# A change to a kernel

A Trainium2 kernel in raw Bass. Each change is traced through the code before it is run; then its result is given, and at the end why.

## The inputs

From the reference program:

~~~python
kernel_name = 'mk_metaformer_d1_conv_nchw512_r2_c18b30'
~~~

The reference program's inputs, by name, type and shape:

~~~text
x: float32 [8, 256, 32, 32]
L0_conv_qkv_w: float32 [768, 256, 1, 1]
L0_conv_agg_dw_w: float32 [768, 1, 5, 5]
L0_conv_agg_pw_w: float32 [768, 8, 1, 1]
L0_conv_proj_w: float32 [256, 512, 1, 1]
L0_conv_bn_gamma: float32 [256]
L0_conv_bn_beta: float32 [256]
L0_conv_bn_mean: float32 [256]
L0_conv_bn_var: float32 [256]
L0_ffn_router_w: float32 [11, 256]
L0_ffn_W1: float32 [6, 256, 341]
L0_ffn_b1: float32 [6, 341]
L0_ffn_W2: float32 [6, 341, 256]
L0_ffn_b2: float32 [6, 256]
~~~

## The kernel

This version passes the check below. Parts that the changes do not touch are left out, as marked.

~~~python
import numpy as np
from contextlib import ExitStack
import concourse.bass as bass
from concourse import mybir
F32 = mybir.dt.float32
F16 = mybir.dt.float16
U32 = mybir.dt.uint32
ALU = mybir.AluOpType
ACT = mybir.ActivationFunctionType
AX_X = mybir.AxisListType.X
P = 128
B, C, HH, WW = 8, 256, 32, 32
T = HH * WW
CT = C // P
QKV = 3 * C
QT = QKV // P
DIM = 8
TAPS = 5
E, F = 6, 341
FT = (E * F + P - 1) // P
NP_ = 11
CH = 512
NCH = T // CH
TT = T // P
HG = P // DIM
RD = P + HG
WB = 2
GB = 4
LAG = 3
X_SCALE, W_SCALE, G_SCALE = 256.0, 64.0, 16.0
LN_C_EPS, LN_T_EPS, ATT_EPS, BN_EPS = 1e-6, 1e-5, 1e-15, 1e-5
CENTER = (TAPS // 2) * TAPS + TAPS // 2
LAST_TAP = CENTER + 1
BASE_TAPS = [CENTER + TAPS, CENTER - TAPS, CENTER - 1, CENTER + 2 * TAPS, CENTER - 2 * TAPS, CENTER - 2]
PAIRS = (1, 2, 0)
def base_taps(s, m):
    return (0 if m in (2, 3) else len(BASE_TAPS)) if s == 0 else 3
def tap_order(s, pair):
    skip = BASE_TAPS[:base_taps(s, 2 * pair)] + [CENTER, LAST_TAP]
    return [CENTER] + [t for t in range(TAPS * TAPS) if t not in skip] + [LAST_TAP, None]
def tap_ops(s):
    return [(pair, tap, m) for pair in PAIRS for tap in tap_order(s, pair) for m in (2 * pair, 2 * pair + 1)]
def schedule():
    o = []
    waiting = []
    stream = [(s, f) for s in range(B) for f in range(NCH * FT)]
    todo = list(stream)
    given = set()
    def give(it):
        o.append(it)
        given.add(it)
    def second(k):
        s, n = stream[k]
        give(("second", s, n))
        if n % FT == FT - 1:
            give(("final", s, n // FT))
    def fill(k, s):
        for _ in range(k):
            if not todo or todo[0][0] > s:
                return
            i = len(stream) - len(todo)
            n = todo.pop(0)
            assert ("low", n[0], 1) in given
            give(("ffn",) + n)
            if i > 0:
                assert ("exp", stream[i - 1][0]) in given
                give(("gsplit",) + stream[i - 1])
            if i >= LAG:
                second(i - LAG)
    def based(items, n=1):
        for it in items:
            give(it)
            for b in waiting[:n]:
                give(b)
            del waiting[:n]
    def rest():
        for b in waiting:
            give(b)
        waiting.clear()
    def qkv(s, a, n=1):
        for m in (a, a + 1):
            based([("qkv", s, m, c) for c in range(NCH)], n)
            waiting.extend(("base", s, m, i) for i in range(base_taps(s, m)))
    def agg(s, a, n=1):
        based([("agg", s, m, c) for m in (a, a + 1) for c in range(NCH)], n)
    for j in range(-1, B + 2):
        d, c, a = 0 <= j < B, 1 <= j <= B, 0 <= j + 1 < B
        old, new = j - 2, j - 1
        n = 3 if j == 0 else 1
        if c:
            agg(new, 0)
            fill(1, old)
            for t in range(TT):
                based([("att", new, 1, t)])
                if t % 2:
                    fill(1, old)
            give(("scale", new, 1))
        if d:
            qkv(j, 0, n)
        if c:
            fill(1, old)
            based([("back", new, 1, ch, g) for ch in range(NCH) for g in range(2)])
            fill(1, old)
            based([("proj", new, ch, m) for ch in range(NCH) for m in range(CT)])
            give(("squares", new, 1))
            give(("sums", new, 1))
        if d:
            give(("relu_q", j))
            for t in range(TT):
                based([("tok", j, t)], n)
                if t % 2:
                    fill(1, old)
        if c:
            based([("stats", new, 1, 0)])
            give(("rnorm", new, 1))
            fill(2, old)
            based([("rbc", new, 1, ch) for ch in range(NCH)])
            give(("apply", new, 1))
            fill(2, old)
            give(("high", new, 1))
            give(("low", new, 1))
        if d:
            based([("kv", j, 0, g) for g in range(2)], n)
            give(("mask", j, 0))
        if c:
            based([("logits", new)])
        fill(NCH * FT, old)
        if a:
            give(("squares", j + 1, 0))
            give(("sums", j + 1, 0))
        if j == -1:
            give(("weights", 0))
        if c:
            give(("exp", new))
        fill(2, new)
        if a:
            based([("stats", j + 1, 0, i) for i in range(2)])
            give(("rnorm", j + 1, 0))
            fill(2, new)
            based([("rbc", j + 1, 0, ch) for ch in range(NCH)])
            give(("apply", j + 1, 0))
        if j == -1:
            give(("weights", 1))
        if d:
            for t in range(TT):
                based([("att", j, 0, t)], n)
                if t % 2:
                    fill(1, new)
            give(("scale", j, 0))
        if a:
            give(("high", j + 1, 0))
            give(("low", j + 1, 0))
        fill(2, new)
        if d:
            based([("back", j, 0, ch, g) for ch in range(NCH) for g in range(2)], n)
            rest()
            agg(j, 2)
            fill(1, new)
        if a:
            qkv(j + 1, 2)
            fill(1, new)
        if d:
            agg(j, 4)
            fill(1, new)
        if a:
            qkv(j + 1, 4)
            fill(1, new)
        if d:
            based([("kv", j, 1, g) for g in range(2)])
            give(("mask", j, 1))
        rest()
    k = len(stream)
    assert not todo
    give(("gsplit",) + stream[-1])
    for i in range(k - LAG, k):
        second(i)
    return o
ORDER = schedule()
BANKED = ("qkv", "agg", "kv", "stats", "rbc", "att", "back", "proj", "tok", "logits", "ffn")
FILL = {it: n for n, it in enumerate([it for it in ORDER if it[0] in BANKED])}
BASE_NO = {it[1:]: n + 1 for n, it in enumerate([it for it in ORDER if it[0] == "base"])}
def taps_before(s, pair):
    done = sum(len(tap_ops(i)) for i in range(s))
    return done + sum(2 * len(tap_order(s, p)) for p in PAIRS[:PAIRS.index(pair)])
def taps_done(s, pair):
    return taps_before(s, pair) + 2 * len(tap_order(s, pair))
def norm_before():
    runs = [(it[1], it[2]) for it in ORDER if it[0] == "squares"]
    return dict(zip(runs[1:], runs))
def sum_b_before():
    users, prev, table = {}, {}, {}
    for it in ORDER:
        if it[0] == "proj":
            prev, slots = dict(users), [it[3]]
        elif it[0] == "final":
            prev, slots = dict(users), range(CT)
        else:
            continue
        for m in slots:
            table[it[:2] + (it[2], m, it[0])] = prev.get(m)
            users[m] = (it[0], it[1], it[2])
    return table
NORM_BEFORE = norm_before()
SUM_B_BEFORE = sum_b_before()
def build(nc, x, w_qkv, w_dw, w_pw, w_proj, bn, bn_rows, w_router, w1, b1, w2, b2, parts, out):
    with ExitStack() as ctx:
        def sb(name, shape, dt=F32):
            return ctx.enter_context(nc.sbuf_tensor(name, shape, dt))
        def sem(name):
            return ctx.enter_context(nc.semaphore(name))
# ... lines 211 to 228 left out
        xa = sb("xa", [P, CT, T])
        nrm = sb("nrm", [P, CT, T])
        xh, xl = (sb(n, [P, CT, T], F16) for n in ("xh", "xl"))
        yrs = [sb(f"yr{i}", [P, CT, T]) for i in range(2)]
        ths, tls = ([sb(f"{n}{i}", [P, CT, T], F16) for i in range(2)] for n in ("th", "tl"))
        rb = sb("rb", [P, T])
        qkvs = sb("qkvs", [P, QT, T])
        dwo = sb("dwo", [P, QT, T])
        qr = sb("qr", [P, 2, T])
        kt = sb("kt", [P, TT, 2, P])
# ... lines 239 to 243 left out
        den = sb("den", [P, TT, 2, HG])
        sum_b = sb("sum_b", [P, 2, CH])
        hb = sb("hb", [P, GB, CH])
# ... lines 247 to 250 left out
        us = sb("us", [P, CT])
# ... lines 252 to 261 left out
        ewg = [sb(f"ewg{i}", [P, FT + E]) for i in range(2)]
# ... lines 263 to 267 left out
        dacc = ctx.enter_context(nc.psum_tensor("dacc", [P, 2, T], F32))
        acc = ctx.enter_context(nc.psum_tensor("acc", [P, CT, CH], F32))
        wbk = [ctx.enter_context(nc.psum_tensor(f"wbk{i}", [P, CH], F32)) for i in range(WB)]
# ... lines 271 to 274 left out
        x_loaded = sem("x_loaded")
# ... lines 276 to 292 left out
        bank_drained = sem("bank_drained")
        squared = [sem(f"squared{i}") for i in range(2)]
# ... lines 295 to 297 left out
        normed = [sem(f"normed{i}") for i in range(2)]
        high_made = [sem(f"high_made{i}") for i in range(2)]
        low_made = [sem(f"low_made{i}") for i in range(2)]
# ... lines 301 to 304 left out
        rden_made = [sem(f"rden_made{i}") for i in range(2)]
        att_scaled = [sem(f"att_scaled{i}") for i in range(2)]
        q_relued = sem("q_relued")
        y_made = sem("y_made")
        max_made = sem("max_made")
        exp_made = sem("exp_made")
        route = sem("route")
        g_high = sem("g_high")
        g_scaled = sem("g_scaled")
# ... lines 314 to 318 left out
        pool_gate = sem("pool_gate")
        dve_gate = sem("dve_gate")
        NB = CT * NCH
        ROUTE = 13
        block = ctx.enter_context(nc.Block())
        def drained(it):
            return FILL[it] + 1
        def clip(tap):
            dy, dx = tap // TAPS - TAPS // 2, tap % TAPS - TAPS // 2
            oy, iy, ny = max(0, -dy), max(0, dy), HH - abs(dy)
            ox, ix, nx = max(0, -dx), max(0, dx), WW - abs(dx)
            return (slice(oy, oy + ny), slice(ox, ox + nx)), (slice(iy, iy + ny), slice(ix, ix + nx))
        @block.sync
        def _(sp):
            sp.dma_start(wqr, w_qkv.rearrange("(k p) n -> p k n", p=P)).then_inc(wq_loaded, 16)
            sp.dma_start(xa[:], x[0].rearrange("(k p) n -> p k n", p=P)).then_inc(x_loaded, 16)
            sp.dma_start(w1r, w1.rearrange("(k p) n -> p k n", p=P)).then_inc(w1_loaded, 16)
            sp.dma_start(rws[:], w_router.rearrange("(k p) n -> p k n", p=P)).then_inc(w1_loaded, 16)
            sp.dma_start(bnc[:], bn).then_inc(bn_loaded, 16)
            for i in range(2):
                sp.dma_start(bnr[:, i, :], bn_rows[i:i + 1, :].to_broadcast([P, C])).then_inc(bn_loaded, 16)
            sp.dma_start(wp[:], w_proj.rearrange("(k p) n -> p k n", p=P)).then_inc(bn_loaded, 16)
            for i in range(2):
# ... lines 342 to 350 left out
            for i in range(2):
                sp.dma_start(yrs[i][:], x[i].rearrange("(k p) n -> p k n", p=P)).then_inc(yr_loaded, 16)
            for it in ORDER:
                if it[0] == "apply" and it[2] == 0 and it[1] + 1 < B:
                    s = it[1]
                    sp.wait_ge(normed[0], s * 2 + 2)
                    sp.dma_start(xa[:], x[s + 1].rearrange("(k p) n -> p k n", p=P)).then_inc(x_loaded, 16)
                elif it[0] == "final":
                    s, c = it[1:]
                    yr = yrs[s % 2]
                    sp.wait_ge(out_made, s * NB + (c + 1) * CT)
                    sp.dma_start(out[s, :, c * CH:(c + 1) * CH].rearrange("(k p) n -> p k n", p=P),
                                 yr[:, :, c * CH:(c + 1) * CH]).then_inc(out_stored, 16)
                    if c == NCH - 1 and s + 2 < B:
                        sp.wait_ge(out_stored, (s + 1) * (16 * NCH))
                        sp.dma_start(yr[:], x[s + 2].rearrange("(k p) n -> p k n", p=P)).then_inc(yr_loaded, 16)
            sp.wait_ge(out_stored, B * NCH * 16)
        @block.tensor
        def _(pe):
# ... lines 370 to 386 left out
            def split_product(dst, wh, wl, dh, dl, m, c):
                parts = [(w, d, k) for w, d in ((wh, dh), (wh, dl), (wl, dh)) for k in range(CT)]
                for i, (w, d, k) in enumerate(parts):
                    last = nc.tensor.matmul(dst, w[:, k, m * P:(m + 1) * P], d[:, k, c * CH:(c + 1) * CH],
                                            start=(i == 0), stop=(i == len(parts) - 1))
                return last
            def second(s, f):
                c, t = f // FT, f % FT
                pe.wait_ge(g_low, s * (NCH * FT) + (f + 1))
                for m in range(CT):
                    if t == 0 and s + c > 0:
                        pe.wait_ge(acc_drained, (s * NCH + c - 1) * CT + (m + 1))
                    for i, (w, d) in enumerate(((w2h, gh), (w2h, gl), (w2l, gh))):
                        last = nc.tensor.matmul(acc[:, m, :], w[:, t, m * P:(m + 1) * P], d[:, f % GB, :],
                                                start=(t == 0 and i == 0), stop=(t == FT - 1 and i == 2),
                                                skip_group_check=True)
                if t == FT - 1:
                    last.then_inc(summed_up, 1)
# ... lines 405 to 499 left out
        def _(act):
            act.wait_ge(consts_made, 1)
            def sum_b_free(it, m):
                prev = SUM_B_BEFORE[it[:2] + (it[2], m, it[0])]
                if prev:
                    act.wait_ge(y_made if prev[0] == "proj" else out_made, prev[1] * NB + prev[2] * CT + m + 1)
            for it in ORDER:
                what, s = it[:2]
                if what == "weights":
# ... lines 509 to 514 left out
                    else:
                        act.wait_ge(w1_centred, 4)
                        nc.scalar.activation(w1h[:], w1r, ACT.Copy, scale=W_SCALE).then_inc(w_high, 1)
                        act.wait_ge(w2_loaded, 32)
                        for i in range(2):
                            nc.scalar.activation(w2h[:, i * (FT // 2):(i + 1) * (FT // 2)], w2r[i], ACT.Copy,
                                                 scale=W_SCALE).then_inc(w_high, 1)
                    continue
                if what == "base":
# ... lines 524 to 526 left out
                    if i == 0:
                        if s == 0:
                            act.wait_ge(weights_ready, 1)
                        act.wait_ge(bank_drained, drained(("qkv", s, m, NCH - 1)))
                        (oy, ox), (iy, ix) = clip(BASE_TAPS[0])
                        d3 = dwo[:, m, :].rearrange("p (y x) -> p y x", x=WW)
                        ins = nc.scalar.activation(d3[:, oy, :], x3[:, iy, :], ACT.Copy, scale=w)
                    else:
                        if BASE_NO[s, m, i] > 2:
                            act.wait_ge(tap_added, BASE_NO[s, m, i] - 2)
                        ins = nc.scalar.activation(tapb[:, i % 2, :], qkvs[:, m, :], ACT.Copy, scale=w)
                    ins.then_inc(tap_scaled, 1)
                    continue
                if what == "high":
                    L = it[2]
                    for m in range(CT):
                        act.wait_ge(normed[L], s * 2 + (m + 1))
                        if L == 0:
                            nc.scalar.activation(xh[:, m, :], nrm[:, m, :], ACT.Copy).then_inc(high_made[0], 1)
                        else:
                            nc.scalar.activation(ths[s % 2][:, m, :], nrm[:, m, :], ACT.Copy,
                                                 accum_out=us[:, m:m + 1]).then_inc(high_made[1], 1)
                    continue
                if what == "gsplit":
                    f = it[2]
                    if f == 0:
                        act.wait_ge(route, s * ROUTE + ROUTE)
                    act.wait_ge(bank_drained, drained(("ffn", s, f)))
                    w = ewg[s % 2][:, f % FT:f % FT + 1]
                    nc.scalar.activation(gh[:, f % GB, :], hb[:, f % GB, :], ACT.Copy, scale=w).then_inc(g_high, 1)
                    continue
                if what == "squares":
                    L = it[2]
                    if L == 0:
                        act.wait_ge(x_loaded, s * 16 + 16)
                    else:
                        act.wait_ge(y_made, s * NB + NB)
                    if (s, L) in NORM_BEFORE:
                        ps, pL = NORM_BEFORE[s, L]
                        act.wait_ge(low_made[pL], ps * 2 + 2)
                    for m in range(CT):
                        nc.scalar.activation(nrm[:, m, :], (xa, yrs[s % 2])[L][:, m, :], ACT.Square
                                             ).then_inc(squared[L], 1)
                    continue
                if what == "relu_q":
                    act.wait_ge(bank_drained, drained(("qkv", s, 1, NCH - 1)))
                    for g in range(2):
                        nc.scalar.activation(qr[:, g, :], qkvs[:, g, :], ACT.Relu).then_inc(q_relued, 1)
                    continue
                if what == "exp":
                    act.wait_ge(max_made, s + 1)
                    nc.scalar.activation(ex[:, 0:NP_], lg[:, 0:NP_], ACT.Exp, bias=rt[:, 0:1],
                                         accum_out=rt[:, 1:2]).then_inc(exp_made, 1)
                    nc.scalar.activation(rt[:, 2:4], mx[:, 0:2], ACT.Exp, bias=rt[:, 0:1]).then_inc(exp_made, 1)
                    continue
                if what == "final":
                    c = it[2]
                    act.wait_ge(summed_up, s * NCH + (c + 1))
                    for m in range(CT):
                        sum_b_free(it, m)
# ... lines 587 to 592 left out
                n = FILL[it]
                act.wait_ge(bank_filled, n + 1)
                b = wbk[n % WB]
                if what == "qkv":
                    m, c = it[2:]
                    if c == 0 and m % 2 == 0 and s > 0:
                        act.wait_ge(taps, taps_done(s - 1, m // 2))
                        if m == 0:
                            act.wait_ge(q_relued, s * 2)
                    last = nc.scalar.activation(qkvs[:, m, c * CH:(c + 1) * CH], b[:], ACT.Copy,
                                                scale=1.0 / (X_SCALE * W_SCALE))
# ... lines 604 to 648 left out
        def _(pool):
            chain = [0]
            def after(ins):
                chain[0] += 1
                ins.then_inc(setup_pool, 1)
                pool.wait_ge(setup_pool, chain[0])
# ... lines 655 to 671 left out
            def norm_sums(s, L):
                src = (xa, yrs[s % 2])[L]
                if L == 0:
                    pool.wait_ge(x_loaded, s * 16 + 16)
                else:
                    pool.wait_ge(y_made, s * NB + NB)
                nc.gpsimd.tensor_tensor(rb[:, :], src[:, 0, :], src[:, 1, :], ALU.add).then_inc(summed[L], 1)
                pool.wait_ge(squared[L], s * 2 + 2)
                nc.gpsimd.tensor_tensor(nrm[:, 0, :], nrm[:, 0, :], nrm[:, 1, :], ALU.add).then_inc(summed[L], 1)
            def norm_scale(s, L):
                pool.wait_ge(bank_drained, drained(("stats", s, L, 1 - L)))
                m, q = st[L][:, 0, :], st[L][:, 1, :]
                nc.gpsimd.tensor_tensor(sv[L][:, 0, :], m, m, ALU.mult).then_inc(ln_chain[L], 1)
                pool.wait_ge(ln_chain[L], s * 4 + 1)
                nc.gpsimd.tensor_tensor(sv[L][:, 1, :], q, sv[L][:, 0, :], ALU.subtract).then_inc(ln_chain[L], 1)
                pool.wait_ge(ln_chain[L], s * 4 + 2)
                pool.sem_inc(pool_gate, 1)
                nc.gpsimd.tensor_scalar(sv[L][:, 2, :], sv[L][:, 1, :], 1.0, (LN_C_EPS, LN_T_EPS)[L], ALU.mult, ALU.add
                                        ).then_inc(ln_chain[L], 1)
                pool.wait_ge(ln_chain[L], s * 4 + 3)
                nc.gpsimd.tensor_tensor(sv[L][:, 3, :], sv[L][:, 2, :], mhalf[:], ALU.pow).then_inc(ln_chain[L], 1)
                pool.wait_ge(ln_chain[L], s * 4 + 4)
                nc.gpsimd.tensor_tensor(rb[:].rearrange("p (t n) -> p t n", n=P),
                                        ident[:].unsqueeze(1).to_broadcast([P, TT, P]),
                                        sv[L][:, 3, :].unsqueeze(2).to_broadcast([P, TT, P]),
                                        ALU.mult).then_inc(diag_made[L], 1)
            def norm_apply(s, L):
                src = (xa, yrs[s % 2])[L]
                pool.wait_ge(bank_drained, drained(("rbc", s, L, NCH - 1)))
                for m in range(CT):
                    nc.gpsimd.tensor_tensor(nrm[:, m, :], src[:, m, :], rb[:, :], ALU.mult).then_inc(normed[L], 1)
            def lows(s, L):
                high, low = ((xh, xl), (ths[s % 2], tls[s % 2]))[L]
                for m in range(CT):
                    pool.wait_ge(high_made[L], s * 2 + (m + 1))
                    nc.gpsimd.tensor_tensor(low[:, m, :], nrm[:, m, :], high[:, m, :], ALU.subtract
                                            ).then_inc(low_made[L], 1)
            def mask_kv(s, h):
                pool.wait_ge(bank_drained, drained(("kv", s, h, 1)))
                pool.sem_inc(pool_gate, 1)
                for g in range(2):
                    nc.gpsimd.tensor_tensor(kvm[:, g, 0:P], kvr[:, g, 0:P], blk[:], ALU.mult).then_inc(kvm_made[h], 1)
                    nc.gpsimd.tensor_scalar(kvm[:, g, P:RD], hm[:], kvr[:, g, P:P + 1], 0.0, ALU.mult, ALU.add
                                            ).then_inc(kvm_made[h], 1)
            def scale_att(s, h):
                for c in range(NCH):
                    pool.wait_ge(rden_made[h], s * 2 + (c + 1))
                    tl = slice(c * (CH // P), (c + 1) * (CH // P))
                    v = kt[:, tl].rearrange("p t g (h i) -> p (t g h) i", i=DIM)
                    r = den[:, tl].rearrange("p t g h -> p (t g h)").unsqueeze(2).to_broadcast([P, CH // P * 2 * HG, DIM])
                    nc.gpsimd.tensor_tensor(v, v, r, ALU.mult).then_inc(att_scaled[h], 1)
            for it in ORDER:
                what, s = it[:2]
                if what == "sums":
                    norm_sums(s, it[2])
                elif what == "base":
                    m, i = it[2:]
                    no = BASE_NO[s, m, i]
                    pool.wait_ge(tap_scaled, no)
                    d3 = dwo[:, m, :].rearrange("p (y x) -> p y x", x=WW)
                    if i == 0:
                        pool.sem_inc(pool_gate, 1)
                        ins = nc.gpsimd.memset(d3[:, HH - 1:HH, :], 0.0)
                    else:
                        pool.wait_ge(tap_added, no - 1)
                        (oy, ox), (iy, ix) = clip(BASE_TAPS[i])
                        t3 = tapb[:, i % 2, :].rearrange("p (y x) -> p y x", x=WW)
                        ins = nc.gpsimd.tensor_tensor(d3[:, oy, ox], d3[:, oy, ox], t3[:, iy, ix], ALU.add)
                    ins.then_inc(tap_added, 1)
                elif what == "low":
                    lows(s, it[2])
                elif what == "rnorm":
                    norm_scale(s, it[2])
                elif what == "apply":
                    norm_apply(s, it[2])
                elif what == "mask":
                    mask_kv(s, it[2])
                elif what == "scale":
                    scale_att(s, it[2])
                elif what == "proj":
                    c, m = it[2:]
                    if c == 0 and m == 0:
                        pool.wait_ge(yr_loaded, s * 16 + 16)
                    pool.wait_ge(bank_drained, drained(it))
                    v = yrs[s % 2][:, m, c * CH:(c + 1) * CH]
                    nc.gpsimd.tensor_tensor(v, v, sum_b[:, m, :], ALU.add).then_inc(y_made, 1)
                elif what == "final":
                    c = it[2]
                    for m in range(CT):
                        pool.wait_ge(acc_drained, s * NB + (c * CT + m + 1))
                        v = yrs[s % 2][:, m, c * CH:(c + 1) * CH]
                        nc.gpsimd.tensor_tensor(v, v, sum_b[:, m, :], ALU.add).then_inc(out_made, 1)
                elif what == "gsplit":
                    f = it[2]
                    no = s * (NCH * FT) + (f + 1)
                    pool.wait_ge(g_high, no)
                    pool.sem_inc(pool_gate, 1)
                    nc.gpsimd.tensor_scalar(hb[:, f % GB, :], hb[:, f % GB, :], ewg[s % 2][:, f % FT:f % FT + 1],
                                            0.0, ALU.mult, ALU.add).then_inc(g_scaled, 1)
                    pool.wait_ge(g_scaled, no)
                    nc.gpsimd.tensor_tensor(gl[:, f % GB, :], hb[:, f % GB, :], gh[:, f % GB, :], ALU.subtract
                                            ).then_inc(g_low, 1)
        @block.vector
        def _(dve):
            dve.wait_ge(q_means, 1)
            for k in range(CT):
                nc.vector.tensor_tensor(wqr[:, k, 0:CH], wqr[:, k, 0:CH], wbk[0][:], ALU.subtract).then_inc(q_centred, 1)
                nc.vector.tensor_tensor(wqr[:, k, CH:QKV], wqr[:, k, CH:QKV], wbk[1][:, 0:QKV - CH], ALU.subtract
                                        ).then_inc(q_centred, 1)
            dve.wait_ge(bn_loaded, 64)
            nc.vector.tensor_scalar(bnr[:, 1, :], bnr[:, 1, :], BN_EPS, None, ALU.add).then_inc(setup_dve, 1)
            nc.vector.tensor_scalar(bnc[:, 3, :], bnc[:, 3, :], BN_EPS, None, ALU.add).then_inc(setup_dve, 1)
            dve.wait_ge(q_high, 1)
            nc.vector.scalar_tensor_tensor(out=wql[:], in0=wqr, scalar=W_SCALE, in1=wqh[:],
                                           op0=ALU.mult, op1=ALU.subtract).then_inc(q_split, 1)
            dve.wait_ge(w1_means, 1)
            for k in range(CT):
# ... lines 789 to 795 left out
            dve.wait_ge(setup_dve, 4)
            nc.vector.tensor_tensor(bnr[:, 0, :], bnr[:, 0, :], bnr[:, 1, :], ALU.mult).then_inc(setup_dve, 1)
            nc.vector.tensor_tensor(bnc[:, 0, :], bnc[:, 0, :], bnc[:, 3, :], ALU.mult).then_inc(setup_dve, 1)
            dve.wait_ge(setup_dve, 6)
            nc.vector.tensor_tensor(bnc[:, 2, :], bnc[:, 2, :], bnc[:, 0, :], ALU.mult).then_inc(setup_dve, 1)
# ... lines 801 to 818 left out
            def rden_task(s, h, c):
                dve.wait_ge(bank_drained, drained(("att", s, h, (c + 1) * (CH // P) - 1)))
                tl = slice(c * (CH // P), (c + 1) * (CH // P))
                nc.vector.reciprocal(den[:, tl], den[:, tl]).then_inc(rden_made[h], 1)
            def max_task(s):
                dve.wait_ge(bank_drained, drained(("logits", s)))
                dve.sem_inc(dve_gate, 1)
                nc.vector.max(mx[:], lg[:]).then_inc(route, 1)
                dve.wait_ge(route, s * ROUTE + 1)
                dve.sem_inc(dve_gate, 1)
                nc.vector.max_index(ix[:], mx[:], lg[:]).then_inc(route, 1)
                nc.vector.tensor_scalar(rt[:, 0:1], mx[:, 0:1], -1.0, None, ALU.mult).then_inc(max_made, 1)
            def route_task(j):
                dve.wait_ge(exp_made, j * 2 + 2)
                nc.vector.reciprocal(rt[:, 4:5], rt[:, 1:2]).then_inc(route, 1)
                dve.wait_ge(route, j * ROUTE + 3)
                nc.vector.tensor_scalar(rt[:, 6:8], rt[:, 2:4], rt[:, 4:5], None, ALU.mult, ALU.add,
                                        accum_out=rt[:, 8:9]).then_inc(route, 1)
                nc.vector.tensor_copy(rt[:, 12:14], ix[:, 0:2]).then_inc(route, 1)
                dve.wait_ge(route, j * ROUTE + 5)
                nc.vector.reciprocal(rt[:, 9:10], rt[:, 8:9]).then_inc(route, 1)
                dve.wait_ge(route, j * ROUTE + 6)
                nc.vector.tensor_scalar(rt[:, 10:12], rt[:, 6:8], rt[:, 9:10], None, ALU.mult).then_inc(route, 1)
                dve.wait_ge(route, j * ROUTE + 7)
                for i in range(2):
                    ins = nc.vector.tensor_scalar(wsel[:, i, :], iota11[:], rt[:, 12 + i:13 + i], rt[:, 10 + i:11 + i],
                                                  ALU.is_equal, ALU.mult)
                ins.then_inc(route, 1)
                dve.wait_ge(route, j * ROUTE + 8)
                nc.vector.tensor_tensor(wsel[:, 0, :], wsel[:, 0, :], wsel[:, 1, :], ALU.add).then_inc(route, 1)
                dve.wait_ge(route, j * ROUTE + 9)
            def ew_task(j, par):
                nc.vector.tensor_tensor(ewt[:], pws[:], wsel[:, 0, :].unsqueeze(1).to_broadcast([P, FT + E, NP_]),
                                        ALU.mult).then_inc(ew_chain, 1)
                dve.wait_ge(ew_chain, j * 2 + 1)
                nc.vector.reduce_sum(ewr[:], ewt[:], axis=AX_X).then_inc(ew_chain, 1)
                dve.wait_ge(ew_chain, j * 2 + 2)
                nc.vector.scalar_tensor_tensor(out=ews[par][:], in0=ewr[:], scalar=1e-6, in1=ewr[:],
                                               op0=ALU.is_gt, op1=ALU.mult).then_inc(route, 1)
                dve.wait_ge(route, j * ROUTE + 10)
                nc.vector.tensor_tensor(obt[:], b2s[:], ews[par][:, FT:FT + E].unsqueeze(1).to_broadcast([P, CT, E]),
                                        ALU.mult).then_inc(route, 1)
                dve.wait_ge(route, j * ROUTE + 11)
                nc.vector.reduce_sum(obs[par][:], obt[:], axis=AX_X).then_inc(route, 1)
                dve.wait_ge(route, j * ROUTE + 12)
                nc.vector.tensor_scalar(ewg[par][:], ews[par][:], G_SCALE, None, ALU.mult).then_inc(route, 1)
            def small_task(what, s):
                if what[0] == "rden":
                    rden_task(s, what[1], what[2])
                elif what[0] == "max":
                    max_task(s)
                else:
                    route_task(s)
                    ew_task(s, s % 2)
            OF_LAST = {14: ("rden", 1, 0), 20: ("rden", 1, 1), 74: ("max",), 84: ("route",)}
            OF_THIS = {94: ("rden", 0, 0), 100: ("rden", 0, 1)}
            for s in range(B + 1):
                if s == B:
                    for n in sorted(OF_LAST):
                        small_task(OF_LAST[n], s - 1)
                    continue
                for n, (pair, tap, m) in enumerate(tap_ops(s)):
# ... lines 881 to 888 left out
                    if no > 1:
                        dve.wait_ge(taps, no - 1)
                    if tap is None:
                        ins = nc.vector.tensor_copy(o3[:, :, WW - 1:WW], a3[:, :, WW - 1:WW])
                    elif tap == CENTER:
                        w = dww[:, m, tap:tap + 1]
                        if base_taps(s, m):
                            dve.wait_ge(tap_added, BASE_NO[s, m, base_taps(s, m) - 1])
                            ins = nc.vector.scalar_tensor_tensor(out=dacc[:, m % 2, :], in0=qkvs[:, m, :], scalar=w,
                                                                 in1=dwo[:, m, :], op0=ALU.mult, op1=ALU.add)
                        else:
                            dve.wait_ge(bank_drained, drained(("qkv", s, m, NCH - 1)))
                            ins = nc.vector.tensor_scalar(dacc[:, m % 2, :], qkvs[:, m, :], w, None, ALU.mult)
                    else:
# ... lines 903 to 923 left out
def kernel(x, L0_conv_qkv_w, L0_conv_agg_dw_w, L0_conv_agg_pw_w, L0_conv_proj_w, L0_conv_bn_gamma, L0_conv_bn_beta,
# ... lines 925 to 927 left out
    def by_part(a):
        a = np.asarray(a)
        return a.reshape(C // DIM, 3, DIM, -1).transpose(1, 0, 2, 3).reshape(QKV, -1)
# ... lines 931 to 955 left out
    args = [nc.dram_tensor(n, a.shape, F32, kind="ExternalInput").ap() for n, a in arrays.items()]
    out = nc.dram_tensor("out", (B, C, T), F32, kind="ExternalOutput").ap()
# ... lines 958 to 961 left out
~~~

## The check

Each version is built for the chip and then run in the instruction-level simulator with its race detector on. The run must end, and the outputs must be finite and agree with the reference within bounds. A version can fail by a data race, a semaphore race, a deadlock, NaN or inf, wrong values, a read of memory that it has not written, or a refusal by the build. The simulator fills memory that was never written with NaN and refuses most reads of bytes that still belong to an earlier tile.

## Change 1, to the kernel above

~~~diff
--- before.py
+++ after.py
@@ -42,141 +42,179 @@
     return [(pair, tap, m) for pair in PAIRS for tap in tap_order(s, pair) for m in (2 * pair, 2 * pair + 1)]
 def schedule():
     o = []
+    given = set()
     waiting = []
     stream = [(s, f) for s in range(B) for f in range(NCH * FT)]
     todo = list(stream)
-    given = set()
-    def give(it):
-        o.append(it)
-        given.add(it)
+    def give(*items, n=1):
+        for it in items:
+            o.append(it)
+            given.add(it)
+            if it[0] in BANKED and n > 1:
+                base(n)
+    def base(n):
+        o.extend(waiting[:n])
+        del waiting[:n]
+    def rest():
+        base(len(waiting))
+    def add_base(s, a):
+        waiting.extend(("base", s, m, i) for m in (a, a + 1) for i in range(base_taps(s, m)))
     def second(k):
         s, n = stream[k]
         give(("second", s, n))
         if n % FT == FT - 1:
             give(("final", s, n // FT))
-    def fill(k, s):
+    def fill(k):
         for _ in range(k):
-            if not todo or todo[0][0] > s:
-                return
-            i = len(stream) - len(todo)
-            n = todo.pop(0)
-            assert ("low", n[0], 1) in given
-            give(("ffn",) + n)
-            if i > 0:
-                assert ("exp", stream[i - 1][0]) in given
-                give(("gsplit",) + stream[i - 1])
-            if i >= LAG:
-                second(i - LAG)
-    def based(items, n=1):
-        for it in items:
-            give(it)
-            for b in waiting[:n]:
-                give(b)
-            del waiting[:n]
-    def rest():
-        for b in waiting:
-            give(b)
-        waiting.clear()
-    def qkv(s, a, n=1):
-        for m in (a, a + 1):
-            based([("qkv", s, m, c) for c in range(NCH)], n)
-            waiting.extend(("base", s, m, i) for i in range(base_taps(s, m)))
-    def agg(s, a, n=1):
-        based([("agg", s, m, c) for m in (a, a + 1) for c in range(NCH)], n)
-    for j in range(-1, B + 2):
-        d, c, a = 0 <= j < B, 1 <= j <= B, 0 <= j + 1 < B
-        old, new = j - 2, j - 1
+            if todo and ("exp", todo[0][0]) in given:
+                i = len(stream) - len(todo)
+                give(("ffn",) + todo.pop(0))
+                if i > 0:
+                    give(("gsplit",) + stream[i - 1])
+                if i >= LAG:
+                    second(i - LAG)
+            base(1)
+    def left(s):
+        return sum(it[0] == s for it in todo)
+    def qkv(s, m):
+        return [("qkv", s, m, ch) for ch in range(NCH)]
+    def agg(s, m):
+        return [("agg", s, m, ch) for ch in range(NCH)]
+    def norm_in(s):
+        return [[("squares", s, 0, 0)], [("squares", s, 0, 1), ("sums", s, 0)],
+                [("stats", s, 0, 0)], [("stats", s, 0, 1), ("rnorm", s, 0)],
+                [("rbc", s, 0, 0), ("rbc", s, 0, 1)], [("apply", s, 0, 0)], [("apply", s, 0, 1)]]
+    def norm_out(s):
+        return [[("high", s, 0, 0)], [("low", s, 0, 0), ("high", s, 0, 1)], [("low", s, 0, 1)]]
+    give(("squares", 0, 0, 0), ("squares", 0, 0, 1), ("sums", 0, 0), ("weights", 0), ("stats", 0, 0, 0),
+         ("stats", 0, 0, 1), ("rnorm", 0, 0), ("rbc", 0, 0, 0), ("rbc", 0, 0, 1), ("apply", 0, 0, 0),
+         ("apply", 0, 0, 1), ("weights", 1), ("high", 0, 0, 0), ("low", 0, 0, 0), ("high", 0, 0, 1), ("low", 0, 0, 1))
+    give(*[it for m in range(2, QT) for it in qkv(0, m)])
+    add_base(0, 2)
+    add_base(0, 4)
+    for j in range(B + 1):
+        d, c, a, f = j < B, j >= 1, j + 1 < B, j + 2 < B
+        new, nxt = j - 1, j + 1
         n = 3 if j == 0 else 1
         if c:
-            agg(new, 0)
-            fill(1, old)
+            give(*agg(new, 0), *agg(new, 1))
+            fill(1)
             for t in range(TT):
-                based([("att", new, 1, t)])
-                if t % 2:
-                    fill(1, old)
-            give(("scale", new, 1))
+                give(("att", new, 1, t))
+                if t == 3:
+                    fill(1)
+                    give(("scale", new, 1, 0))
+            give(("scale", new, 1, 1))
+        if j == 0:
+            for group in norm_in(1)[:2]:
+                give(*group)
         if d:
-            qkv(j, 0, n)
+            give(*qkv(j, 0), *qkv(j, 1), n=n)
+            add_base(j, 0)
+            if j == 0:
+                for group in norm_in(1)[2:]:
+                    give(*group, n=n)
+        out = norm_out(nxt) if a else [[], [], []]
         if c:
-            fill(1, old)
-            based([("back", new, 1, ch, g) for ch in range(NCH) for g in range(2)])
-            fill(1, old)
-            based([("proj", new, ch, m) for ch in range(NCH) for m in range(CT)])
-            give(("squares", new, 1))
-            give(("sums", new, 1))
+            fill(2)
+            give(*[("back", new, 1, ch, g) for ch in range(NCH) for g in range(2)])
+            fill(1)
+            give(("proj", new, 0, 0), *out[0])
+            give(("proj", new, 0, 1))
+            give(("proj", new, 1, 0), *out[1])
+            give(("proj", new, 1, 1))
+        else:
+            give(*out[0], *out[1])
+        toks = [("tok", j, t) for t in range(TT)] if d else []
+        give(*toks[:2], n=n)
+        if c:
+            if not d:
+                fill(2)
+            give(*out[2], ("squares", new, 1, 0))
+            give(*toks[2:4])
+            give(("squares", new, 1, 1), ("sums", new, 1))
+            give(*toks[4:])
+        else:
+            give(*out[2], *toks[2:], n=n)
         if d:
-            give(("relu_q", j))
-            for t in range(TT):
-                based([("tok", j, t)], n)
-                if t % 2:
-                    fill(1, old)
+            give(("relu_q", j, 0))
+            give(("kv", j, 0, 0), ("kv", j, 0, 1), n=n)
+            give(("mask", j, 0), ("relu_q", j, 1))
         if c:
-            based([("stats", new, 1, 0)])
-            give(("rnorm", new, 1))
-            fill(2, old)
-            based([("rbc", new, 1, ch) for ch in range(NCH)])
-            give(("apply", new, 1))
-            fill(2, old)
-            give(("high", new, 1))
-            give(("low", new, 1))
+            fill(1)
+            give(("stats", new, 1, 0), ("rnorm", new, 1))
+            fill(1)
         if d:
-            based([("kv", j, 0, g) for g in range(2)], n)
-            give(("mask", j, 0))
+            give(*[("att", j, 0, t) for t in range(4)], n=n)
         if c:
-            based([("logits", new)])
-        fill(NCH * FT, old)
-        if a:
-            give(("squares", j + 1, 0))
-            give(("sums", j + 1, 0))
-        if j == -1:
-            give(("weights", 0))
+            fill(1 if d else 2)
+            give(("rbc", new, 1, 0), ("rbc", new, 1, 1), ("apply", new, 1, 0), ("apply", new, 1, 1))
+        if d:
+            give(("scale", j, 0, 0))
+            give(*[("att", j, 0, t) for t in range(4, TT)], n=n)
         if c:
+            give(("high", new, 1, 0))
+            fill(1 if d else 2)
+            give(("high", new, 1, 1))
+        if d:
+            give(("scale", j, 0, 1))
+        if c:
+            give(("low", new, 1, 0), ("low", new, 1, 1))
+            if a:
+                give(*qkv(nxt, 2))
+            give(("logits", new))
+        if d:
+            give(*[("back", j, 0, ch, g) for ch in range(NCH) for g in range(2)], n=n)
+        if c:
+            if a:
+                give(*qkv(nxt, 3))
+            else:
+                fill(1)
+            fill(left(new - 1) - 2)
             give(("exp", new))
-        fill(2, new)
-        if a:
-            based([("stats", j + 1, 0, i) for i in range(2)])
-            give(("rnorm", j + 1, 0))
-            fill(2, new)
-            based([("rbc", j + 1, 0, ch) for ch in range(NCH)])
-            give(("apply", j + 1, 0))
-        if j == -1:
-            give(("weights", 1))
+        rest() if j == 0 else None
         if d:
-            for t in range(TT):
-                based([("att", j, 0, t)], n)
-                if t % 2:
-                    fill(1, new)
-            give(("scale", j, 0))
-        if a:
-            give(("high", j + 1, 0))
-            give(("low", j + 1, 0))
-        fill(2, new)
+            give(*agg(j, 2), *agg(j, 3))
+            if a and c:
+                add_base(nxt, 2)
+        if j == 0:
+            give(*qkv(1, 2), *qkv(1, 3))
+            add_base(1, 2)
+        fill(2)
         if d:
-            based([("back", j, 0, ch, g) for ch in range(NCH) for g in range(2)], n)
-            rest()
-            agg(j, 2)
-            fill(1, new)
-        if a:
-            qkv(j + 1, 2)
-            fill(1, new)
-        if d:
-            agg(j, 4)
-            fill(1, new)
-        if a:
-            qkv(j + 1, 4)
-            fill(1, new)
-        if d:
-            based([("kv", j, 1, g) for g in range(2)])
+            for group in norm_in(j + 2) if f else [[]] * 4:
+                give(*group)
+                fill(1)
+            fill(1)
+            give(*agg(j, 4))
+            fill(1)
+            give(*agg(j, 5))
+            fill(1)
+            if a:
+                for m in (4, 5):
+                    for it in qkv(nxt, m):
+                        give(it)
+                        fill(1)
+                add_base(nxt, 4)
+            else:
+                fill(4)
+            give(("kv", j, 1, 0))
+            fill(2)
+            give(("kv", j, 1, 1))
+            fill(1)
             give(("mask", j, 1))
-        rest()
+            while left(new) > KEEP and new >= 0:
+                fill(1)
     k = len(stream)
-    assert not todo
+    fill(k)
+    rest()
     give(("gsplit",) + stream[-1])
     for i in range(k - LAG, k):
         second(i)
     return o
+KEEP = 9
+BANKED = ("qkv", "agg", "kv", "stats", "rbc", "att", "back", "proj", "tok", "logits", "ffn")
 ORDER = schedule()
-BANKED = ("qkv", "agg", "kv", "stats", "rbc", "att", "back", "proj", "tok", "logits", "ffn")
 FILL = {it: n for n, it in enumerate([it for it in ORDER if it[0] in BANKED])}
 BASE_NO = {it[1:]: n + 1 for n, it in enumerate([it for it in ORDER if it[0] == "base"])}
 def taps_before(s, pair):
@@ -185,7 +223,7 @@
 def taps_done(s, pair):
     return taps_before(s, pair) + 2 * len(tap_order(s, pair))
 def norm_before():
-    runs = [(it[1], it[2]) for it in ORDER if it[0] == "squares"]
+    runs = [(it[1], it[2]) for it in ORDER if it[0] == "squares" and it[3] == 0]
     return dict(zip(runs[1:], runs))
 def sum_b_before():
     users, prev, table = {}, {}, {}
@@ -351,7 +389,7 @@
             for i in range(2):
                 sp.dma_start(yrs[i][:], x[i].rearrange("(k p) n -> p k n", p=P)).then_inc(yr_loaded, 16)
             for it in ORDER:
-                if it[0] == "apply" and it[2] == 0 and it[1] + 1 < B:
+                if it[0] == "apply" and it[2:] == (0, CT - 1) and it[1] + 1 < B:
                     s = it[1]
                     sp.wait_ge(normed[0], s * 2 + 2)
                     sp.dma_start(xa[:], x[s + 1].rearrange("(k p) n -> p k n", p=P)).then_inc(x_loaded, 16)
@@ -538,14 +576,13 @@
                     ins.then_inc(tap_scaled, 1)
                     continue
                 if what == "high":
-                    L = it[2]
-                    for m in range(CT):
-                        act.wait_ge(normed[L], s * 2 + (m + 1))
-                        if L == 0:
-                            nc.scalar.activation(xh[:, m, :], nrm[:, m, :], ACT.Copy).then_inc(high_made[0], 1)
-                        else:
-                            nc.scalar.activation(ths[s % 2][:, m, :], nrm[:, m, :], ACT.Copy,
-                                                 accum_out=us[:, m:m + 1]).then_inc(high_made[1], 1)
+                    L, m = it[2:]
+                    act.wait_ge(normed[L], s * 2 + (m + 1))
+                    if L == 0:
+                        nc.scalar.activation(xh[:, m, :], nrm[:, m, :], ACT.Copy).then_inc(high_made[0], 1)
+                    else:
+                        nc.scalar.activation(ths[s % 2][:, m, :], nrm[:, m, :], ACT.Copy,
+                                             accum_out=us[:, m:m + 1]).then_inc(high_made[1], 1)
                     continue
                 if what == "gsplit":
                     f = it[2]
@@ -554,24 +591,25 @@
                     act.wait_ge(bank_drained, drained(("ffn", s, f)))
                     w = ewg[s % 2][:, f % FT:f % FT + 1]
                     nc.scalar.activation(gh[:, f % GB, :], hb[:, f % GB, :], ACT.Copy, scale=w).then_inc(g_high, 1)
+                    nc.scalar.activation(hb[:, f % GB, :], hb[:, f % GB, :], ACT.Copy, scale=w).then_inc(g_scaled, 1)
                     continue
                 if what == "squares":
-                    L = it[2]
-                    if L == 0:
-                        act.wait_ge(x_loaded, s * 16 + 16)
-                    else:
-                        act.wait_ge(y_made, s * NB + NB)
-                    if (s, L) in NORM_BEFORE:
-                        ps, pL = NORM_BEFORE[s, L]
-                        act.wait_ge(low_made[pL], ps * 2 + 2)
-                    for m in range(CT):
-                        nc.scalar.activation(nrm[:, m, :], (xa, yrs[s % 2])[L][:, m, :], ACT.Square
-                                             ).then_inc(squared[L], 1)
+                    L, m = it[2:]
+                    if m == 0:
+                        if L == 0:
+                            act.wait_ge(x_loaded, s * 16 + 16)
+                        else:
+                            act.wait_ge(y_made, s * NB + NB)
+                        if (s, L) in NORM_BEFORE:
+                            ps, pL = NORM_BEFORE[s, L]
+                            act.wait_ge(low_made[pL], ps * 2 + 2)
+                    nc.scalar.activation(nrm[:, m, :], (xa, yrs[s % 2])[L][:, m, :], ACT.Square
+                                         ).then_inc(squared[L], 1)
                     continue
                 if what == "relu_q":
-                    act.wait_ge(bank_drained, drained(("qkv", s, 1, NCH - 1)))
-                    for g in range(2):
-                        nc.scalar.activation(qr[:, g, :], qkvs[:, g, :], ACT.Relu).then_inc(q_relued, 1)
+                    g = it[2]
+                    act.wait_ge(bank_drained, drained(("qkv", s, g, NCH - 1)))
+                    nc.scalar.activation(qr[:, g, :], qkvs[:, g, :], ACT.Relu).then_inc(q_relued, 1)
                     continue
                 if what == "exp":
                     act.wait_ge(max_made, s + 1)
@@ -695,17 +733,15 @@
                                         ident[:].unsqueeze(1).to_broadcast([P, TT, P]),
                                         sv[L][:, 3, :].unsqueeze(2).to_broadcast([P, TT, P]),
                                         ALU.mult).then_inc(diag_made[L], 1)
-            def norm_apply(s, L):
+            def norm_apply(s, L, m):
                 src = (xa, yrs[s % 2])[L]
                 pool.wait_ge(bank_drained, drained(("rbc", s, L, NCH - 1)))
-                for m in range(CT):
-                    nc.gpsimd.tensor_tensor(nrm[:, m, :], src[:, m, :], rb[:, :], ALU.mult).then_inc(normed[L], 1)
-            def lows(s, L):
+                nc.gpsimd.tensor_tensor(nrm[:, m, :], src[:, m, :], rb[:, :], ALU.mult).then_inc(normed[L], 1)
+            def lows(s, L, m):
                 high, low = ((xh, xl), (ths[s % 2], tls[s % 2]))[L]
-                for m in range(CT):
-                    pool.wait_ge(high_made[L], s * 2 + (m + 1))
-                    nc.gpsimd.tensor_tensor(low[:, m, :], nrm[:, m, :], high[:, m, :], ALU.subtract
-                                            ).then_inc(low_made[L], 1)
+                pool.wait_ge(high_made[L], s * 2 + (m + 1))
+                nc.gpsimd.tensor_tensor(low[:, m, :], nrm[:, m, :], high[:, m, :], ALU.subtract
+                                        ).then_inc(low_made[L], 1)
             def mask_kv(s, h):
                 pool.wait_ge(bank_drained, drained(("kv", s, h, 1)))
                 pool.sem_inc(pool_gate, 1)
@@ -713,13 +749,12 @@
                     nc.gpsimd.tensor_tensor(kvm[:, g, 0:P], kvr[:, g, 0:P], blk[:], ALU.mult).then_inc(kvm_made[h], 1)
                     nc.gpsimd.tensor_scalar(kvm[:, g, P:RD], hm[:], kvr[:, g, P:P + 1], 0.0, ALU.mult, ALU.add
                                             ).then_inc(kvm_made[h], 1)
-            def scale_att(s, h):
-                for c in range(NCH):
-                    pool.wait_ge(rden_made[h], s * 2 + (c + 1))
-                    tl = slice(c * (CH // P), (c + 1) * (CH // P))
-                    v = kt[:, tl].rearrange("p t g (h i) -> p (t g h) i", i=DIM)
-                    r = den[:, tl].rearrange("p t g h -> p (t g h)").unsqueeze(2).to_broadcast([P, CH // P * 2 * HG, DIM])
-                    nc.gpsimd.tensor_tensor(v, v, r, ALU.mult).then_inc(att_scaled[h], 1)
+            def scale_att(s, h, c):
+                pool.wait_ge(rden_made[h], s * 2 + (c + 1))
+                tl = slice(c * (CH // P), (c + 1) * (CH // P))
+                v = kt[:, tl].rearrange("p t g (h i) -> p (t g h) i", i=DIM)
+                r = den[:, tl].rearrange("p t g h -> p (t g h)").unsqueeze(2).to_broadcast([P, CH // P * 2 * HG, DIM])
+                nc.gpsimd.tensor_tensor(v, v, r, ALU.mult).then_inc(att_scaled[h], 1)
             for it in ORDER:
                 what, s = it[:2]
                 if what == "sums":
@@ -739,15 +774,15 @@
                         ins = nc.gpsimd.tensor_tensor(d3[:, oy, ox], d3[:, oy, ox], t3[:, iy, ix], ALU.add)
                     ins.then_inc(tap_added, 1)
                 elif what == "low":
-                    lows(s, it[2])
+                    lows(s, *it[2:])
                 elif what == "rnorm":
                     norm_scale(s, it[2])
                 elif what == "apply":
-                    norm_apply(s, it[2])
+                    norm_apply(s, *it[2:])
                 elif what == "mask":
                     mask_kv(s, it[2])
                 elif what == "scale":
-                    scale_att(s, it[2])
+                    scale_att(s, *it[2:])
                 elif what == "proj":
                     c, m = it[2:]
                     if c == 0 and m == 0:
@@ -764,10 +799,6 @@
                 elif what == "gsplit":
                     f = it[2]
                     no = s * (NCH * FT) + (f + 1)
-                    pool.wait_ge(g_high, no)
-                    pool.sem_inc(pool_gate, 1)
-                    nc.gpsimd.tensor_scalar(hb[:, f % GB, :], hb[:, f % GB, :], ewg[s % 2][:, f % FT:f % FT + 1],
-                                            0.0, ALU.mult, ALU.add).then_inc(g_scaled, 1)
                     pool.wait_ge(g_scaled, no)
                     nc.gpsimd.tensor_tensor(gl[:, f % GB, :], hb[:, f % GB, :], gh[:, f % GB, :], ALU.subtract
                                             ).then_inc(g_low, 1)
@@ -870,8 +901,8 @@
                 else:
                     route_task(s)
                     ew_task(s, s % 2)
-            OF_LAST = {14: ("rden", 1, 0), 20: ("rden", 1, 1), 74: ("max",), 84: ("route",)}
-            OF_THIS = {94: ("rden", 0, 0), 100: ("rden", 0, 1)}
+            OF_LAST = {10: ("rden", 1, 0), 14: ("rden", 1, 1), 68: ("max",), 76: ("route",)}
+            OF_THIS = {56: ("rden", 0, 0), 64: ("rden", 0, 1)}
             for s in range(B + 1):
                 if s == B:
                     for n in sorted(OF_LAST):
~~~

### Trace

1. The hunks, in order.
 - `schedule()` is rewritten. `squares`, `apply`, `high` and `low` gain an m index, `relu_q` a g index and `scale` a c index. Bases are emitted by `fill` or by `n > 1`. `KEEP = 9` is new and `BANKED` moves above `ORDER`.
 - `norm_before` filters on `it[3] == 0`.
 - SP reloads xa at `apply(s,0,1)`.
 - ACT `high`, `squares` and `relu_q` do one slice per item. ACT `gsplit` gains an in-place scale of hb that increments g_scaled.
 - Pool `norm_apply`, `lows` and `scale_att` do one slice each. Pool `gsplit` loses the g_high wait, the gate increment and the scaling.
 - DVE small tasks move to ops 10, 14, 68, 76 and to 56, 64.

2. Names. `schedule` looks up `BANKED` and `KEEP` when called, and both are bound before `ORDER = schedule()`. Closures `base` and `left` exist before first use. An empty group makes `give()` a no-op. This hunk builds.

3. Does the base stream reach every consumer in time? For s>=1 each m has 3 bases, 6 per pair. `add_base(nxt,2)` is followed in the same iteration by 2+7+1+1+1+4 = 16 fills (f true), so all 6 go out. `add_base(nxt,4)` gets 2+1 fills plus the `while` ones; at most 3 remain. The next iteration does 1+1 fills, adds 6 for pair 0, then 2+1+1+1+1+1 = 7 before `exp`. That is 9 places for 9 bases, and the pair-2 bases leave first, before `scale(j,0,0)`. When f is false the 16 become 13, still above 6. At j=0, twelve bases for m 4,5 leave during four `qkv` items with n=3, and twelve for m 0,1 during two stats and two rbc items. No consumer precedes its base.

4. Can a base write dwo while agg of the earlier sample reads it? `add_base(nxt,2)` follows `agg(j,2)` and `agg(j,3)`; `add_base(nxt,4)` follows agg 4 and 5; `add_base(j,0)` follows `agg(new,0/1)`. ACT handled those agg banks (`act.wait_ge(bank_filled, n + 1)`) before the base write, so PE had read dwo. Pool's memset waits tap_scaled, which comes later still.

5. DVE placement. For s>=1 `tap_order` has 1+20+2 = 23 entries, 46 ops per pair; pair 1 is 0..45, pair 2 is 46..91. For s=0 the pairs have 52, 40, 40.
 - Ops 10 and 14 need `att(j-1,1,3)` and `att(j-1,1,7)`, which open iteration j. The ACT items before them need taps of j-1 only.
 - Ops 56 and 64 need `att(j,0,3)` and `att(j,0,7)`. Before these, ACT has no wait on taps of sample j; `qkv(nxt,2)` comes later and waits for 46 ops of j.
 - Op 68 needs `logits(new)`. ACT drains `qkv(nxt,2)` before it, which needs pair 1 only.
 - Op 76 needs `exp(new)`, given before `agg(j,4)` and `qkv(nxt,4)`, the first items that need all of pair 2.
 For s=0, 56 and 64 lie in pair 2, whose bases are out. The order has no cycle here.

6. nrm and rb are shared by both norms. The sequence of squares is (0,0), (1,0), (2,0), (0,1), (3,0), (1,1)... Before (2,0) come the lows of (1,0); before (0,1) comes `out[2]` with `low(2,0,1)`; before (3,0) come both lows of (0,1). `NORM_BEFORE` gives exactly these and ACT waits `low_made[pL]` at ps*2+2. Slice 1 of squares follows slice 0 on ACT. rb is reused by `sums` only after both applies of the previous norm in Pool order, and between them stand that norm's lows, which wait `high_made`, raised by ACT after its `normed` wait.

7. xh and xl. `high(j+1,0,m)` now precedes `tok(j,t)`. All `qkv(j,*)` are drained by ACT first (m 2..5 in iteration j-1, m 0,1 just before), so those reads are safe. Does tok read xh or qkvs? Its PE lines are left out, so this stays open. If it reads qkvs, the overwrite by `qkv(nxt,2)` comes after tok and kv in ACT's order.

8. relu_q split. `relu_q(j,1)` now comes after `kv(j,0,*)`. If PE's left-out q_relued wait sits at att, it is met; if it sat at tok or kv it would block. The printed lines do not show it. qr's readers `att(new,1)` and `proj(new)` are drained before either relu.

9. kt and den. `tok(j)` follows the drained `back(new,1)`. `scale(j,0,0)` touches tokens 0:4 while att 4..7 write tokens 4:8, disjoint. `att_scaled` still reaches s*2+2 in the same order. `back(j,0)` follows both.

10. gsplit. ACT reads hb into gh, then overwrites hb in place with `scale=w`; both operands are SBUF, legal for ACTIVATE. Does Pool see gh complete without g_high? It waits `g_scaled, no`, incremented by the instruction after the gh write on the same engine, and the Trainium skill's PSUM page calls ScalarE's queue strict FIFO. That is weaker than a printed statement about write completion. The second instruction's write to hb follows the first's reads on the same engine, with no wait between the two. The value is unchanged: hb*w in fp32.

11. Slots of hb and gh, GB=4. The order is ffn i, gsplit i-1, second i-3. ffn i's bank fills after PE passed second(i-4), which waited g_low for i-4, so Pool has read both hb and gh there. For i=4, g_low >= 1 covers slot 0. gh slot 0 is rewritten after ffn 4 drained, hence after second(0).

12. Fill counts and parity buffers. FT = 16, 32 ffn items per sample. At j=1, after `exp(0)`, 19 fills leave 13 and the while loop brings it to 9. At j=2 the nine fills before `exp(1)` bring it to 0; the `left(..)-2` term is negative and does nothing. All gsplits and finals of new-2 precede `exp(new)` on ACT, so DVE's rewrite of ewg and obs at that parity follows. ths of parity new is rewritten after ffn of new-2, ordered by later drained banks. At j=7, 16 fills leave 16, reduced to 9; j=8 then empties the stream through `fill(k)`.

13. yrs. `final(new-2,1)` is given in iteration j-1, before `proj(new)` in j; the reload is waited by `yr_loaded`. SP meets `apply` and `final` in ORDER, so its waits are topological. `SUM_B_BEFORE` is rebuilt from the same ORDER.

14. Weighing. No printed line shows a fault. The riskiest new access is Pool's read of gh, closed by `pool.wait_ge(g_scaled, no)` behind ACT's FIFO queue. What remains is unseen PE code, for tok's operand (step 7) and the q_relued wait (step 8), plus how strictly same-engine order is taken. A pass is the forecast; a race would be next, then a deadlock.

Verdict before the run: it passes the check (chance of passing: 73 in 100).

### Result

The version passed the check.

## Why change 1 passed

A near version deadlocked:

~~~text
DeadlockException: Deadlock detected!
simulate(): machine quiescent with 64 timeline(s) still parked — deadlock:
  core 0 I-10545: parked on SemWait { wait: SyncWait { sync_type: semaphore, id: 138, ant_name: Some("tap_scaled"), wait_mode: sem_ge_imm, wait_value: Some(55), wait_reg: None }, receive_overhead_ns: 8 }
  core 0 I-12458: parked on SemWait { wait: SyncWait { sync_type: semaphore, id: 122, ant_name: Some("bank_drained"), wait_mode: sem_ge_imm, wait_value: Some(168), wait_reg: None }, receive_overhead_ns: 7 }
[cut]
~~~

From that version to this one:

~~~diff
--- before.py
+++ after.py
@@ -99,6 +99,4 @@
         if c:
             give(*agg(new, 0), *agg(new, 1))
-            if d:
-                add_base(j, 0)
             fill(1)
             for t in range(TT):
@@ -113,6 +111,6 @@
         if d:
             give(*qkv(j, 0), *qkv(j, 1), n=n)
+            add_base(j, 0)
             if j == 0:
-                add_base(0, 0)
                 for group in norm_in(1)[2:]:
                     give(*group, n=n)
~~~

`ACT` takes its items in `ORDER`. A base with i == 0 waits `drained(("qkv", s, m, NCH - 1))`, and `bank_drained` reaches that value only when the same `ACT` loop drains that qkv (the increment itself is left out). So each base must stand after its own qkv. `give(*qkv(j, 0), *qkv(j, 1), n=n)` followed by `add_base(j, 0)` keeps this.

The near version ran `add_base(j, 0)` before `fill(1)`. At j=1 three bases were still queued and took the two early places. At j=2 the queue was empty, since 3 + 4 fills had followed `add_base(2, 4)`. The first `fill(1)` therefore emitted `("base", 2, 0, 0)` before its qkv. Its number is 24 + 18 + 12 + 1 = 55, the value in Pool's parked `tap_scaled` wait. By recount the printed 168 is `drained(("att", 1, 1, 3))`, likely DVE's `rden_task` starved behind `ACT`. `ACT`'s own wait, recounted as 175, falls in the cut text.

The rule comes from the code: an engine cannot pass a wait that only a later item of its own stream satisfies. The message agrees.

The trace in hindsight. The forecast was right. Steps 3 and 5 carried the ordering argument, and the counts of steps 3 and 12 recompute: 16 fills against 6 bases and 9 places for 9 bases (step 3), ffn left 13 then 9 then 0 (step 12). Yet they checked bases only against later consumers and step 4 against earlier agg reads. No step set a base against its own qkv in `ACT`'s order, where the near version broke, so the reasons close only part of the risk. Steps 7 and 8 rested on left-out PE lines for tok's operand and the `q_relued` wait; the pass settles both for the simulator. Step 10's reliance on `ACT` order between the gh and hb writes also passed there; not run on a chip.

To carry over. When a queued item stream is rescheduled, check that each item is queued after the item whose wait it needs on its own engine, and test a trip where the queue is empty, since leftovers can hide the fault in the first trips.
